# Prelude projections on one numbered chunk order, with the values path moved into the query staging buffer

A Trainium2 kernel in raw Bass, reviewed for correctness before it was run.

## The reference

~~~python
import numpy as np
import jax
import jax.numpy as jnp
def _softmax(x, axis=-1):
    return jax.nn.softmax(x, axis=axis)
def _gelu(x):
    return jax.nn.gelu(x, approximate=True)
def _silu(x):
    return jax.nn.silu(x)
def _sigmoid(x):
    return jax.nn.sigmoid(x)
def _layernorm(x, axis=-1, eps=1e-05):
    m = jnp.mean(x, axis=axis, keepdims=True)
    v = jnp.var(x, axis=axis, keepdims=True)
    return (x - m) / jnp.sqrt(v + eps)
def _scatter_add(tgt, idx, src, axis=0):
    return tgt.at[idx].add(src)
def _segment_sum(src, seg, n):
    return jax.ops.segment_sum(src, seg, n)
kernel_name = 'mk_lm_tower_d1_tok_ids1024_r4_5ae3b3'
def setup_inputs(seed: int=0):
    np.random.seed(seed)
    _w = jnp.asarray
    def _rec_inputs():
        import jax
        import jax.numpy as jnp
        _rk = jax.random.key(seed)
        x = jax.random.randint(jax.random.fold_in(_rk, 1), (2, 2048), 0, 24991, jnp.int32)
        return x
    x = _rec_inputs()
    def _L0_tok_setup():
        import jax, jax.numpy as jnp
        import numpy as np
        V, R, D = (25000, 64, 256)
        B, S = (8, 512)
        key = jax.random.key(seed)
        k1, k2, k3, k4 = jax.random.split(key, 4)
        input_ids = jax.random.randint(k1, (B, S), 0, V, dtype=jnp.int64 if jax.config.jax_enable_x64 else jnp.int32)
        U = jax.random.normal(k2, (V, R), dtype=jnp.float32)
        s = jax.random.uniform(k3, (R,), dtype=jnp.float32)
        Vt = jax.random.normal(k4, (R, D), dtype=jnp.float32)
        return {'input': input_ids, 'U': U, 's': s, 'Vt': Vt}
    _L0_tok_all = _L0_tok_setup()
    _L0_tok_in = {k: v for k, v in _L0_tok_all.items() if k in ('U', 's', 'Vt')}
    del _L0_tok_all
    def _L0_attn_setup():
        import jax, jax.numpy as jnp
        import numpy as np
        B, S, H, NH = (1, 1024, 256, 16)
        DH = H // NH
        def _split_heads(x):
            b, s, h = x.shape
            return jnp.transpose(x.reshape(b, s, NH, DH), (0, 2, 1, 3))
        key = jax.random.key(seed)
        ks = jax.random.split(key, 9)
        sc = 0.02
        return {'queries': jax.random.normal(ks[0], (B, S, H), jnp.float32), 'keys': jax.random.normal(ks[1], (B, S, H), jnp.float32), 'values': jax.random.normal(ks[2], (B, S, H), jnp.float32), 'Wq_w': jax.random.normal(ks[3], (H, H), jnp.float32) * sc, 'Wq_b': jax.random.normal(ks[4], (H,), jnp.float32) * sc, 'Wk_w': jax.random.normal(ks[5], (H, H), jnp.float32) * sc, 'Wk_b': jax.random.normal(ks[6], (H,), jnp.float32) * sc, 'Wv_w': jax.random.normal(ks[7], (H, H), jnp.float32) * sc, 'Wv_b': jax.random.normal(ks[8], (H,), jnp.float32) * sc}
    _L0_attn_all = _L0_attn_setup()
    _L0_attn_in = {k: v for k, v in _L0_attn_all.items() if k in ('keys', 'values', 'Wq_w', 'Wq_b', 'Wk_w', 'Wk_b', 'Wv_w', 'Wv_b')}
    del _L0_attn_all
    def _L0_ffn_setup():
        import jax, jax.numpy as jnp
        import numpy as np
        H = 256
        E = 8
        B, S = (4, 512)
        key = jax.random.key(seed)
        k1, k2, k3, k4 = jax.random.split(key, 4)
        x = jax.random.normal(k1, (B, S, H), dtype=jnp.float32)
        wg = jax.random.normal(k2, (H, E), dtype=jnp.float32) * 0.02
        W = jax.random.normal(k3, (E, H, H), dtype=jnp.float32) * 0.02
        b = jax.random.normal(k4, (E, H), dtype=jnp.float32) * 0.02
        return {'x': x, 'wg': wg, 'W': W, 'b': b}
    _L0_ffn_all = _L0_ffn_setup()
    _L0_ffn_in = {k: v for k, v in _L0_ffn_all.items() if k in ('wg', 'W', 'b')}
    del _L0_ffn_all
    return {'x': x, 'L0_tok_U': _L0_tok_in['U'], 'L0_tok_s': _L0_tok_in['s'], 'L0_tok_Vt': _L0_tok_in['Vt'], 'L0_attn_keys': _L0_attn_in['keys'], 'L0_attn_values': _L0_attn_in['values'], 'L0_attn_Wq_w': _L0_attn_in['Wq_w'], 'L0_attn_Wq_b': _L0_attn_in['Wq_b'], 'L0_attn_Wk_w': _L0_attn_in['Wk_w'], 'L0_attn_Wk_b': _L0_attn_in['Wk_b'], 'L0_attn_Wv_w': _L0_attn_in['Wv_w'], 'L0_attn_Wv_b': _L0_attn_in['Wv_b'], 'L0_ffn_wg': _L0_ffn_in['wg'], 'L0_ffn_W': _L0_ffn_in['W'], 'L0_ffn_b': _L0_ffn_in['b']}
def reference(x, L0_tok_U, L0_tok_s, L0_tok_Vt, L0_attn_keys, L0_attn_values, L0_attn_Wq_w, L0_attn_Wq_b, L0_attn_Wk_w, L0_attn_Wk_b, L0_attn_Wv_w, L0_attn_Wv_b, L0_ffn_wg, L0_ffn_W, L0_ffn_b):
    import jax
    import jax.numpy as jnp
    def _L0_tok_ref(input, U, s, Vt):
        import jax, jax.numpy as jnp
        import numpy as np
        V, R, D = (25000, 64, 256)
        B, S = (8, 512)
        weight = U * s @ Vt
        return weight[input]
    def _L0_attn_ref(queries, keys, values, Wq_w, Wq_b, Wk_w, Wk_b, Wv_w, Wv_b):
        import jax, jax.numpy as jnp
        import numpy as np
        B, S, H, NH = (1, 1024, 256, 16)
        DH = H // NH
        def _split_heads(x):
            b, s, h = x.shape
            return jnp.transpose(x.reshape(b, s, NH, DH), (0, 2, 1, 3))
        q = jax.nn.relu(queries @ Wq_w.T + Wq_b)
        k = jax.nn.relu(keys @ Wk_w.T + Wk_b)
        v = jax.nn.relu(values @ Wv_w.T + Wv_b)
        qh, kh, vh = (_split_heads(q), _split_heads(k), _split_heads(v))
        score = jnp.einsum('bhsd,bhtd->bhst', qh, kh) / jnp.sqrt(jnp.float32(DH))
        attn = jax.nn.softmax(score, axis=-1)
        a = jnp.einsum('bhst,bhtd->bhsd', attn, vh)
        a = jnp.transpose(a, (0, 1, 3, 2)).reshape(q.shape[0], q.shape[1], q.shape[2])
        return a + queries
    def _L0_ffn_ref(x, wg, W, b):
        import jax, jax.numpy as jnp
        import numpy as np
        H = 256
        E = 8
        B, S = (4, 512)
        Bb, Ss, Hh = x.shape
        Ee = wg.shape[1]
        T = Bb * Ss
        C = T // Ee
        xt = x.reshape(T, Hh)
        logits = xt @ wg
        probs = jax.nn.softmax(logits, axis=-1)
        idx = jnp.argmax(probs, axis=-1)
        mask = jax.nn.one_hot(idx, Ee, dtype=xt.dtype)
        locations = jnp.cumsum(mask, axis=0) - mask
        mask = mask * (locations < C).astype(xt.dtype)
        gate = jnp.sum(probs * mask, axis=-1)
        loc_s = jnp.sum(locations * mask, axis=-1).astype(jnp.int32)
        loc_oh = jax.nn.one_hot(loc_s, C, dtype=xt.dtype)
        dispatch = mask[:, :, None] * loc_oh[:, None, :]
        combine = gate[:, None, None] * dispatch
        exp_in = jnp.einsum('tec,th->ech', dispatch, xt)
        exp_out = jnp.einsum('ech,efh->ecf', exp_in, W) + b[:, None, :]
        out = jnp.einsum('tec,ecf->tf', combine, exp_out)
        return out.reshape(Bb, Ss, Hh)
    h = _L0_tok_ref(x, L0_tok_U, L0_tok_s, L0_tok_Vt)
    h = h + _L0_attn_ref(_layernorm(h, axis=-1), L0_attn_keys, L0_attn_values, L0_attn_Wq_w, L0_attn_Wq_b, L0_attn_Wk_w, L0_attn_Wk_b, L0_attn_Wv_w, L0_attn_Wv_b)
    h = h + _L0_ffn_ref(_layernorm(h, axis=-1), L0_ffn_wg, L0_ffn_W, L0_ffn_b)
    return h
_drawn_inputs = setup_inputs
def setup_inputs(seed=0):
    import zlib
    import numpy as np
    out = dict(_drawn_inputs(seed))
    spreads = {}
    factors = {'L0_attn_keys': 8.0,
     'L0_attn_values': 8.0,
     'L0_attn_Wq_w': 8.0,
     'L0_attn_Wq_b': 8.0,
     'L0_attn_Wk_w': 8.0,
     'L0_attn_Wk_b': 31.036,
     'L0_attn_Wv_w': 8.0,
     'L0_attn_Wv_b': 58.866,
     'L0_ffn_wg': 5.753,
     'L0_ffn_W': 5.506,
     'L0_ffn_b': 64.0}
    for name, (base, spread) in spreads.items():
        noise = np.random.default_rng([zlib.crc32(name.encode()), seed]).standard_normal(out[name].shape)
        drawn = base * np.exp(spread * noise) if base else spread * noise
        out[name] = jnp.asarray(drawn.astype(out[name].dtype))
    for name, factor in factors.items():
        out[name] = (out[name] * factor).astype(out[name].dtype)
    return out
~~~

## The kernel before

This version passed the check below.

Parts that the change does not touch are left out, as marked.

~~~python
from contextlib import ExitStack
import concourse.bass as bass
import numpy as np
from concourse import mybir
from concourse.bass import ds
ALU = mybir.AluOpType
ACT = mybir.ActivationFunctionType
AX = mybir.AxisListType
F32 = mybir.dt.float32
BF16 = mybir.dt.bfloat16
I32 = mybir.dt.int32
P = 128
V, R = 25000, 64
H = 256
KC = H // P
B, S, T = 2, 2048, 1024
NH = 16
DH = H // NH
HG = 4
NG = NH // HG
SB = 512
NSB = S // SB
NBLK = B * NG * NSB
TT = T // P
J = 8
TG = P * J
NTG = B * S // TG
E = 8
CAP = B * S // E
EPS = 1e-5
SCALE = float(DH) ** -0.5
PIECES = (0, 0, 0, 1, 1, 2)
KPIECES = (0, 1, 2, 0, 1, 0)
KR = 16 * len(PIECES)
AHEAD = 13
PAY = 2 * H + 2
LAST = NBLK * TT
RING = 4
ONE_ONE = float(np.array([0x3F803F80], np.uint32).view(np.float32)[0])
# ... lines 40 to 49 left out
def build(nc, x, U, s_rank, Vt, keys, values, Wq_w, Wq_b, Wk_w, Wk_b, Wv_w, Wv_b, wg, We, be, out):
    with ExitStack() as ctx:
        def sb(name, shape, dt=F32):
            return ctx.enter_context(nc.sbuf_tensor(name, shape, dt))
        def sem(name):
            return ctx.enter_context(nc.semaphore(name))
        q_dram = nc.dram_tensor("q_dram", (3, NBLK, HG * DH, SB), BF16).ap()
        k_dram = nc.dram_tensor("k_dram", (3, H, T), BF16).ap()
        a_dram = nc.dram_tensor("a_dram", (NBLK, P, SB), F32).ap()
        xd_dram = nc.dram_tensor("xd_dram", (E * CAP, PAY), F32).ap()
        rd_dram = nc.dram_tensor("rd_dram", (NBLK, HG, SB), F32).ap()
# ... lines 61 to 124 left out
               for a in (pay_area, probs_area) for n in range(2)]
        x_load = [p[:, 0:HG] for p in pay]
        ZERO_PARTS = 16
        zeros = pay_area[:, 0:E * CAP // ZERO_PARTS // P * PAY]
        gemb = pay_area[:, HG * PAY:HG * PAY + NTG * J * R].rearrange("p (g j r) -> p g j r", g=NTG, j=J)
        keys_in = y_v
        q32 = [q32_v, r_v]
        pieces = [early[:, 4608:7680], pay_area[:, 2 * HG * PAY:2 * HG * PAY + 3072]]
        pieces = [a.bitcast(BF16).rearrange("p (r c t) -> p r c t", r=3, c=KC) for a in pieces]
        SLOT = (0, 1, 0, 1, 0)
        values_in = gemb.rearrange("p g j r -> p (g j r)").rearrange("p (j h) -> p j h", j=J)
        num = [early[:, 0:2048], early[:, 2048:4096]]
        rden = early[:, 4096:4608]
        rdb = [early[:, 4608:6656], vaug[:, 0:2].rearrange("p a b -> p (a b)")]
        y2T = [a.rearrange("p (k t) -> p k t", k=KC) for a in
               [rdb[0]] + 3 * [vaug[:, 2:4].rearrange("p a b -> p (a b)")]]
        xe_T = [vaug[:, 2 + n].rearrange("p (c t) -> p c t", c=KC) for n in range(2)]
        we_load = kst32[:, 0:4096].rearrange("p (e c h) -> p e c h", e=E, c=KC)
        we_T = kst32[:, 4096:8192].rearrange("p (e n) -> p e n", e=E)
        flat = res[:, :, :].rearrange("p g n -> p (g n)")
        y_out = flat[:, 0:4096].rearrange("p (e n h) -> p e n h", e=4, n=HG)
        y_sum = flat[:, 4096:6144].rearrange("p (e n h) -> p e n h", e=2, n=HG)
        bb = flat[:, 6144:7168].rearrange("p (e h) -> p e h", e=4)
        we_now = flat[:, 7168:8192].rearrange("p (e n) -> p e n", e=2)
        ps = ctx.enter_context(nc.psum_tensor("ps", [P, 8, 512], F32))
        MAX_BANK, PV_BANK = 3, 7
        EXP_BANK = (0, 1, 2, 1)
        EXP_BACK = (4, 2, 4, 2)
        names = """w_loaded c_loaded s_loaded keys_loaded values_loaded idx_loaded const_made wT_ready wT_kept
            rows_gathered0 rows_gathered1 rows_gathered2 rows_gathered3 uT_ready uT_kept emb_ready
            prelude_rstd y_ready res_made turned turned_kept projected projected_kept q_split pieces_stored
            k_stacked ones_set ones_row_set ones_made n_chain q_stored0 q_stored1 q_stored2 q_stored3
            q_loaded va_loaded vb_loaded scores_ready exp_done pv_done max_ready max_done max_chain
            mpc_ready mrow_ready m_loaded acc_ready acc_stored
            zeroed att_loaded0 att_loaded1 att_loaded2 att_loaded3 t_chain y2_ready tT_ready tT_kept lg_ready
            lg_shifted ex_ready cnt_ready pre_ready sidx_ready scattered x_loaded0 x_loaded1 x_loaded2 x_loaded3
            xT_ready xT_kept e_ready0 e_ready1 y_free0 y_free1 e_chain y_chain y_out_ready we_kept
            out_stored0 out_stored1 out_stored2 out_stored3 base_stored den_loaded we_loaded rden_ready rden_stored
            h2_ready num_scaled weT_ready weT_kept rstd_ready zset p_chain ohs sp_go pool_go pe_go dve_go""".split()
        sm = {n: sem(n) for n in names}
# ... lines 165 to 168 left out
        def _(sp):
            sp.dma_start(idx[:, :].rearrange("p (b h j) -> p b h j", b=B, j=J),
                         x.rearrange("b (h p j) -> p b h j", p=P, j=J)).then_inc(sm["idx_loaded"], 16)
            for n, w in ((1, Wk_w), (0, Wq_w), (2, Wv_w)):
                sp.dma_start(wload[:, n], w.rearrange("(c p) h -> p c h", p=P)).then_inc(sm["w_loaded"], 16)
            sp.dma_start(srank[:, :], s_rank.rearrange("(r o) -> r o", o=1), allow_slow_non_contiguous=True).then_inc(sm["s_loaded"], 16)
            sp.dma_start(vt[:, :], Vt).then_inc(sm["s_loaded"], 16)
            sp.dma_start(keys_in, keys.rearrange("o (n p) h -> p (o n) h", p=P)).then_inc(sm["keys_loaded"], 16)
            sp.dma_start(bq[:, :], Wq_b.rearrange("(c p) -> p c", p=P), allow_slow_non_contiguous=True).then_inc(sm["c_loaded"], 16)
            sp.dma_start(bk[:, :], Wk_b.rearrange("(c p) -> p c", p=P), allow_slow_non_contiguous=True).then_inc(sm["c_loaded"], 16)
            sp.dma_start(bv[:, :], Wv_b.rearrange("(o h) -> o h", o=1)).then_inc(sm["c_loaded"], 16)
            sp.dma_start(wgs[:, :, :], wg.rearrange("(c p) e -> p c e", p=P)).then_inc(sm["c_loaded"], 16)
            sp.wait_ge(sm["q_split"], 1)
            for r in range(3):
                sp.dma_start(k_dram[r].rearrange("(c p) t -> p c t", p=P), pieces[0][:, r]).then_inc(sm["pieces_stored"], 16)
            sp.wait_ge(sm["pieces_stored"], 48)
            for r, pc in enumerate(KPIECES):
                sp.dma_start(kst[16 * r:16 * r + 16, :].rearrange("p (h t) -> p h t", h=NH),
                             k_dram[pc].rearrange("(h i) t -> i h t", i=DH)).then_inc(sm["k_stacked"], 16)
            def store_q(g):
                sp.wait_ge(sm["q_split"], g + 2)
                for r in range(3):
                    for c in range(KC):
# ... lines 192 to 196 left out
            def load_q(i):
                for r, pc in enumerate(PIECES):
                    sp.dma_start(qst[16 * r:16 * r + 16, ds(i % 4, 1)].rearrange("p o j s -> p (o j) s"),
                                 q_dram[pc, ds(i, 1)].rearrange("o (j i) s -> (o i) j s", i=DH)
                                 ).then_inc(sm["q_loaded"], 16)
            def load_v(i, half):
                n = HALF_V
                sp.dma_start(vblk[:, 4 * half:4 * half + 4].rearrange("p t j c -> p (t j c)"),
                             vaug[:, ds((i // NSB) % NG, 1), half * n:(half + 1) * n].rearrange("p o n -> p (o n)")
                             ).then_inc(sm["vb_loaded" if half else "va_loaded"], 16)
            def load_m(i):
                sp.wait_ge(sm["mrow_ready"], i + 1)
                for c in range(2):
                    row = qst[KR + c:KR + c + 1, ds(i % 4, 1)].rearrange("p o j (t q s) -> p (o j t) q s", q=4, s=32)
                    for q in range(4):
                        sp.dma_start(row[:, :, q, :], mrow[32 * q + 16 * c:32 * q + 16 * c + 16, :]
                                     ).then_inc(sm["m_loaded"], 16)
            HALF_V = 4 * HG * 32
            store_q(0)
            store_q(1)
            sp.wait_ge(sm["uT_ready"], 2 * NTG)
            sp.dma_start(values_in, values.rearrange("o (n p) h -> p (o n) h", p=P)).then_inc(sm["values_loaded"], 16)
            for g in range(2):
                sp.wait_ge(sm[f"q_stored{g}"], 12 * 16)
            for i in range(3):
                load_q(i)
                if i < 2:
                    sp.wait_ge(sm["q_loaded"], 96 * (i + 1))
            store_q(2)
            store_q(3)
            sp.wait_ge(sm["ones_row_set"], 1)
            sp.wait_ge(sm["projected_kept"], 24)
            load_v(0, 0)
            for g in range(2, NTG):
                sp.wait_ge(sm[f"q_stored{g}"], 12 * 16)
            load_m(0)
            def store_acc(i):
                sp.wait_ge(sm["acc_ready"], i + 1)
                sp.dma_start(a_dram[ds(i, 1)].rearrange("o p s -> (o p) s"),
                             acc[:, ds(i % 2, 1)].rearrange("p o s -> p (o s)")).then_inc(sm["acc_stored"], 16)
            def block_sp(i, first=False, more_q=True, more=True, mid=None, end=None):
                sp.wait_ge(sm["pv_done"], TT * i)
                load_v(i, 1)
                if not first:
                    store_acc(i - 1)
                if more_q:
                    sp.wait_ge(sm["scores_ready"], HG * TT * i)
                    sp.wait_ge(sm["q_loaded"], 96 * (i + 3))
                    load_q(i + 3)
                if more:
                    load_m(i + 1)
                    if mid:
                        mid()
                    sp.wait_ge(sm["pv_done"], TT * i + 4)
                    load_v(i + 1, 0)
                if end:
# ... lines 253 to 331 left out
        def _(pool):
# ... lines 333 to 366 left out
            for g in range(NTG):
                pool.wait_ge(sm["sidx_ready"], g + 1)
                for j in range(J):
                    pool.indirect_dma_start(
                        xd_dram, bass.IndirectOffsetOnAxis(ap=sidx[:, g, j:j + 1], axis=0), pay[g][:, j], None,
                        bounds_check=E * CAP - 1, oob_is_err=False).then_inc(sm["scattered"], 16)
            pool.wait_ge(sm["base_stored"], 16 * NTG)
            with pool.Fori(0, E // 4) as u:
                for par in range(4):
                    pool.wait_ge(sm["y_out_ready"], 4 * u + par + 1)
                    stand(pool, "pool_go")
                    for n in range(4):
                        pool.indirect_dma_start(
                            out, bass.IndirectOffsetOnAxis(ap=oidx[:, par, n:n + 1], axis=0), y_out[:, par, n], None,
                            bounds_check=B * S - 1, oob_is_err=False).then_inc(sm[f"out_stored{par}"], 16)
            for par in range(4):
                pool.wait_ge(sm[f"out_stored{par}"], 16 * E)
        @block.tensor
        def _(pe):
            pe.wait_ge(sm["w_loaded"], 48)
            pe.wait_ge(sm["const_made"], 1)
            for n, w in enumerate((1, 0, 2)):
                for k in range(KC):
                    for c in range(KC):
                        mm = pe.transpose(ps[:, n, (k * KC + c) * P:(k * KC + c + 1) * P],
                                          wload[:, w, c, k * P:(k + 1) * P], ident[:, :])
                mm.then_inc(sm["wT_ready"], 1)
            def turn_rows(st, src):
                for m in range(4):
                    k, q = m // 2, m % 2
                    if m >= 2:
                        pe.wait_ge(sm["turned_kept"], 4 * st + m - 1)
                    elif st:
                        pe.wait_ge(sm["projected_kept"], 4 * (st - 1) + m + 3)
                    for n in range(4):
                        mm = pe.transpose(ps[:, 6 + m % 2, n * P:(n + 1) * P], src[:, 4 * q + n, k * P:(k + 1) * P], ident[:, :])
                    mm.then_inc(sm["turned"], 1)
            def project(st, w):
                pe.wait_ge(sm["turned_kept"], 4 * st + 4)
                for m in range(4):
                    if m >= 2:
                        pe.wait_ge(sm["projected_kept"], 4 * st + m - 1)
                    c, n = m // 2, m % 2
                    for k in range(KC):
                        mm = pe.matmul(ps[:, 6 + m % 2, :], wT[:, w, k, c * P:(c + 1) * P],
                                       yT_v[:, k, n * 512:(n + 1) * 512], start=(k == 0), stop=(k == 1))
                    mm.then_inc(sm["projected"], 1)
            V_STAGE = NTG + 1
            def values_step(step):
                m = step % 4
                if step == 0:
                    pe.wait_ge(sm["values_loaded"], 16)
                    pe.wait_ge(sm["c_loaded"], 4 * 16)
                    pe.wait_ge(sm["ones_made"], 1)
                if step == 4:
                    pe.wait_ge(sm["turned_kept"], 4 * V_STAGE + 4)
                if m >= 2:
                    pe.wait_ge(sm["turned_kept" if step < 4 else "projected_kept"], 4 * V_STAGE + m - 1)
                if step < 4:
                    k, q = m // 2, m % 2
                    for n in range(4):
                        mm = pe.transpose(ps[:, m % 2, n * P:(n + 1) * P], values_in[:, 4 * q + n, k * P:(k + 1) * P], ident[:, :])
                    mm.then_inc(sm["turned"], 1)
                else:
                    for u in range(2):
                        n, o = 2 * m + u, ps[:, m % 2, u * H:(u + 1) * H]
                        for k in range(KC):
                            pe.matmul(o, yT_v[:, k, n * P:(n + 1) * P], wT[:, 2, k, :], start=(k == 0), stop=False)
                        mm = pe.matmul(o, ones[0:1, :], bv[:, :], start=False, stop=True)
                    mm.then_inc(sm["projected"], 1)
            def embed(g):
                pe.wait_ge(sm[f"rows_gathered{g}"], 16 * J)
                if g == 0:
                    pe.wait_ge(sm["wT_kept"], 3)
                for q in range(2):
                    for n in range(4):
                        mm = pe.transpose(ps[0:R, q, n * P:(n + 1) * P], gemb[:, g, 4 * q + n, :], ident[:, :])
                    mm.then_inc(sm["uT_ready"], 1)
                pe.wait_ge(sm["uT_kept"], 2 * g + 2)
                if g:
                    pe.wait_ge(sm["res_made"], g)
                for j in range(J):
                    mm = pe.matmul(ps[:, 2 + j // 2, (j % 2) * H:(j % 2 + 1) * H], uT[:, j * P:(j + 1) * P], vt[:, :],
                                   start=True, stop=True)
                mm.then_inc(sm["emb_ready"], 1)
            def token_group(g):
                pe.wait_ge(sm["y_ready"], g + 1)
                turn_rows(g + 1, y_v)
                project(g + 1, 0)
            pe.wait_ge(sm["s_loaded"], 32)
            embed(0)
            pe.wait_ge(sm["keys_loaded"], 16)
            turn_rows(0, keys_in)
            project(0, 1)
            for g in range(1, NTG):
                embed(g)
                token_group(g - 1)
            token_group(NTG - 1)
            for step in range(4):
                values_step(step)
            pe.wait_ge(sm["k_stacked"], 6 * 16)
            pe.wait_ge(sm["ones_row_set"], 1)
            pe.wait_ge(sm["res_made"], NTG)
            pe.wait_ge(sm["projected_kept"], 4 * (NTG + 1))
            pe.wait_ge(sm["const_made"], 1)
            def maximum(m, t, gi, u):
                if t == 0 and u == 0:
                    pe.wait_ge(sm["q_loaded"], 96 * (m + 1))
                hg = (m // NSB) % NG
                j, half, st = 2 * (t % 2) + u // 2, u % 2, t // 2
                if u % 2 == 0 and not (isinstance(gi, int) and gi == 0):
                    pe.wait_ge(sm["max_done"], 2 * gi + u // 2 - 1)
                mm = pe.matmul(ps[:, MAX_BANK + u, :],
                          qst[0:KR, ds(m % 4, 1), j, st * P:(st + 1) * P].rearrange("p o s -> p (o s)"),
                          kst[0:KR, ds((hg * HG + j) * T + half * 512, 512)],
                          start=True, stop=True)
                if u % 2:
                    mm.then_inc(sm["max_ready"], 1)
            def score(i, t, j):
                hg = (i // NSB) % NG
# ... lines 487 to 489 left out
                pe.matmul(ps[:, EXP_BANK[j], :], kst[0:KR + 2, ds((hg * HG + j) * T + t * P, P)],
                          qst[0:KR + 2, ds(i % 4, 1), j, :].rearrange("p o s -> p (o s)"),
                          start=True, stop=True).then_inc(sm["scores_ready"], 1)
            def pv(i, t):
                pe.wait_ge(sm["exp_done"], HG * (TT * i + t + 1))
                if t == 0:
                    pe.wait_ge(sm["va_loaded"], 16 * (i + 1))
# ... lines 497 to 499 left out
                for j in range(HG):
                    mm = pe.matmul(ps[32 * j:32 * j + 32, PV_BANK, :], vblk[:, t, j, :],
                                   probs[:, 2 * (t % RING) + j // 2, (j % 2) * SB:(j % 2 + 1) * SB],
                                   start=(t == 0), stop=(t == TT - 1))
                mm.then_inc(sm["pv_done"], 1)
            def block_pe(i, first=False, ahead=TT, extra={}):
                pe.wait_ge(sm["m_loaded"], 128 * (i + 1))
                for t in range(TT):
# ... lines 508 to 514 left out
                            if t:
                                pv(i, t - 1)
                            elif not first:
                                pv(i - 1, TT - 1)
                        elif t < ahead:
                            maximum(i + far // TT, far % TT, TT * i + far, int(step[1]))
            for gi in range(AHEAD):
                for u in range(4):
                    maximum(gi // TT, gi % TT, gi, u)
                if gi % 2 and gi < 8:
                    values_step(4 + gi // 2)
            pe.wait_ge(sm["projected_kept"], 4 * V_STAGE + 4)
            block_pe(0, first=True)
            with pe.Fori(0, (NBLK - 4) // 2) as u:
                for par in range(2):
                    block_pe(2 * u + par + 1)
            block_pe(NBLK - 3)
            block_pe(NBLK - 2, ahead=2 * TT - AHEAD)
            TURN_BANK = ((3, 4, 5, 6), (0, 1, 2, 4), (3, 5, 6, 7), (0, 1, 2, 4))
            def turn_y2(g):
                pe.wait_ge(sm["y2_ready"], g + 1)
                for k in range(KC):
                    for q in range(2):
                        for n in range(4):
                            mm = pe.transpose(ps[:, TURN_BANK[g][2 * k + q], n * P:(n + 1) * P],
                                              pay[g][:, 4 * q + n, k * P:(k + 1) * P], ident[:, :])
                        mm.then_inc(sm["tT_ready"], 1)
            def logits(g):
                pe.wait_ge(sm["tT_kept"], 4 * g + 4)
                for j in range(J):
                    for k in range(KC):
                        mm = pe.matmul(ps[:, TURN_BANK[g][0], j * E:(j + 1) * E], y2T[g][:, k, j * P:(j + 1) * P], wgs[:, k, :],
                                       start=(k == 0), stop=(k == 1))
                mm.then_inc(sm["lg_ready"], 1)
            def prefix(g):
                pe.wait_ge(sm["cnt_ready"], g + 1)
                bank = TURN_BANK[g][0]
                pe.matmul(ps[:, bank, 64:64 + E], upper[:, :], cnt[:, :], start=True, stop=True)
                pe.matmul(ps[:, bank, 80:80 + E], ones[:, :], cnt[:, :], start=True, stop=True).then_inc(sm["pre_ready"], 1)
            def turn_we(experts):
                for e in experts:
                    if e >= 3:
                        pe.wait_ge(sm["weT_kept"], e - 2)
                    for k in range(KC):
                        for c in range(KC):
                            mm = pe.transpose(ps[:, 5 + e % 3, (k * KC + c) * P:(k * KC + c + 1) * P],
                                              we_load[:, e, c, k * P:(k + 1) * P], ident[:, :])
                    mm.then_inc(sm["weT_ready"], 1)
            def last_maxima():
                pe.wait_ge(sm["max_done"], 2 * LAST)
                turn_y2(0)
            block_pe(NBLK - 1, ahead=0, extra={1: last_maxima, 4: lambda: logits(0), 7: lambda: prefix(0)})
            pv(NBLK - 1, TT - 1)
            pe.wait_ge(sm["exp_done"], HG * TT * NBLK)
            turn_y2(1)
            logits(1)
# ... lines 571 to 584 left out
            pe.wait_ge(sm["weT_kept"], E)
            pe.wait_ge(sm["sidx_ready"], NTG)
            with pe.Fori(0, E // 4) as u:
                for par in range(4):
                    e, half = 4 * u + par, par % 2
                    pe.wait_ge(sm[f"y_free{half}"], 2 * u + par // 2 + 1)
                    pe.wait_ge(sm[f"x_loaded{par}"], 32 * u + 32)
                    for k in range(KC):
                        for n in range(4):
                            mm = pe.transpose(ps[:, 2 * half + k, n * P:(n + 1) * P], x_load[par][:, n, k * P:(k + 1) * P],
                                              ident[:, :])
                        mm.then_inc(sm["xT_ready"], 1)
                    pe.wait_ge(sm["we_kept"], e + 1)
                    pe.wait_ge(sm["xT_kept"], 2 * e + 2)
                    for n in range(4):
                        o = ps[:, 4 + 2 * half + n // 2, (n % 2) * H:(n % 2 + 1) * H]
                        for k in range(KC):
                            mm = pe.matmul(o, xe_T[half][:, k, n * P:(n + 1) * P], we_now[:, half, k * H:(k + 1) * H],
                                           start=(k == 0), stop=(k == 1))
                        if n % 2:
                            mm.then_inc(sm[f"e_ready{half}"], 1)
        @block.scalar
        def _(act):
            def keep_turned(st):
                if st:
                    act.wait_ge(sm["projected"], 4 * st)
                for m in range(4):
                    act.wait_ge(sm["turned"], 4 * st + m + 1)
                    act.activation(yT_dst(st, m), ps_turned(st, m), ACT.Copy).then_inc(sm["turned_kept"], 1)
            def yT_dst(st, m):
                k, q = m // 2, m % 2
                if st in (0, NTG + 1):
                    return yT_v[:, k, q * 512:(q + 1) * 512]
                return yT_v[:, k].rearrange("p (t j) -> p j t", j=J)[:, 4 * q:4 * q + 4]
            def ps_turned(st, m):
                if st in (0, NTG + 1):
                    return ps[:, (m % 2) if st else 6 + m % 2, :]
                return ps[:, 6 + m % 2, :].rearrange("p (j t) -> p j t", j=4)
            def keep_projected(st, bias, chunks=range(4)):
                if st > 1 and chunks[0] == 0:
                    act.wait_ge(sm["q_split"], st - 1)
                    if st == 2:
                        act.wait_ge(sm["pieces_stored"], 48)
                    else:
                        act.wait_ge(sm[f"q_stored{st - 3}"], 12 * 16)
                for m in chunks:
                    c, n = m // 2, m % 2
                    act.wait_ge(sm["projected"], 4 * st + m + 1)
                    act.activation(q32[SLOT[st]][:, c, n * 512:(n + 1) * 512], ps[:, 6 + m % 2, :], ACT.Relu, bias=bias[:, c:c + 1])
                    act.activation(pieces[SLOT[st]][:, 0, c, n * 512:(n + 1) * 512], ps[:, 6 + m % 2, :], ACT.Relu,
                                   bias=bias[:, c:c + 1]).then_inc(sm["projected_kept"], 1)
            def keep_v():
                act.wait_ge(sm["ones_set"], 1)
                for m in range(4):
                    act.wait_ge(sm["projected"], 4 * (NTG + 1) + m + 1)
                    for u in range(2):
                        dst = vaug[:, :, :].rearrange("p g (t j c) -> p g t j c", t=TT, j=HG)[:, :, 2 * m + u, :, 0:DH]
                        ins = act.activation(dst, ps[:, m % 2, u * H:(u + 1) * H].rearrange("p (g j c) -> p g j c", g=NG, j=HG),
                                             ACT.Relu)
                    ins.then_inc(sm["projected_kept"], 1)
            def keep_u(g):
                if g:
                    act.wait_ge(sm["emb_ready"], g)
                for q in range(2):
                    act.wait_ge(sm["uT_ready"], 2 * g + q + 1)
                    act.activation(uT[:, q * 512:(q + 1) * 512], ps[0:R, q, :], ACT.Identity, scale=srank[:, 0:1]
                                   ).then_inc(sm["uT_kept"], 1)
            def norm_rows(g):
                act.wait_ge(sm["prelude_rstd"], g + 1)
                act.wait_ge(sm["turned"], 4 * (g + 1))
                for j in range(J):
                    ins = act.activation(y_v[:, j, :], ps[:, 2 + j // 2, (j % 2) * H:(j % 2 + 1) * H], ACT.Identity,
                                         bias=nmr[:, g % 2, j:j + 1], scale=rstd[:, g % 2, j:j + 1])
                ins.then_inc(sm["y_ready"], 1)
            act.wait_ge(sm["s_loaded"], 32)
            for g in range(NTG):
                keep_u(g)
                if g == 0:
                    act.wait_ge(sm["c_loaded"], 4 * 16)
                keep_turned(g)
                keep_projected(g, bq if g else bk, range(0, 2))
                norm_rows(g)
                keep_projected(g, bq if g else bk, range(2, 4))
            keep_turned(NTG)
            keep_projected(NTG, bq)
            keep_turned(NTG + 1)
            keep_v()
            act.wait_ge(sm["q_split"], NTG + 1)
            def exps(i, t):
                for j in range(HG):
                    act.wait_ge(sm["scores_ready"], HG * (TT * i + t) + j + 1)
                    if not (isinstance(i, int) and i == 0 and t < RING) and j == 0:
                        act.wait_ge(sm["pv_done"], TT * i + t - RING + 1)
                    act.activation(probs[:, 2 * (t % RING) + j // 2, (j % 2) * SB:(j % 2 + 1) * SB],
                                   ps[:, EXP_BANK[j], :], ACT.Exp, scale=SCALE).then_inc(sm["exp_done"], 1)
                    if j == HG - 2 and t == 0 and isinstance(i, int) and i == NBLK - 1:
                        keep_acc(i - 1)
            def keep_acc(i):
                act.wait_ge(sm["pv_done"], TT * (i + 1))
                act.wait_ge(sm["acc_ready"], i)
                if not (isinstance(i, int) and i < 2):
# ... lines 686 to 704 left out
            def norm_act(g):
                act.wait_ge(sm["rstd_ready"], g + 1)
                for j in range(J):
                    ins = act.activation(pay[g][:, j, 0:H], pay[g][:, j, H:2 * H], ACT.Identity,
                                         bias=nmr[:, g % 2, j:j + 1], scale=rstd[:, g % 2, j:j + 1])
                ins.then_inc(sm["y2_ready"], 1)
            def keep_y2(g):
                act.wait_ge(sm["lg_ready"], g)
                for n in range(4):
                    act.wait_ge(sm["tT_ready"], 4 * g + n + 1)
                    act.activation(y2T[g][:, n // 2, (n % 2) * 512:(n % 2 + 1) * 512], ps[:, ((0, 1, 2, 4), (3, 5, 6, 7))[g == 2][n], :],
                                   ACT.Copy).then_inc(sm["tT_kept"], 1)
            def keep_we(experts):
                for e in experts:
                    act.wait_ge(sm["weT_ready"], e + 1)
                    act.activation(we_T[:, e], ps[:, 5 + e % 3], ACT.Copy).then_inc(sm["weT_kept"], 1)
            keep_y2(1)
            shares(1)
# ... lines 723 to 730 left out
            with act.Fori(0, E // 4) as u:
                for par in range(4):
                    e, half = 4 * u + par, par % 2
                    act.wait_ge(sm[f"y_free{half}"], 2 * u + par // 2 + 1)
                    act.activation(we_now[:, half], we_T[:, ds(e, 1)].rearrange("p o n -> p (o n)"), ACT.Copy
                                   ).then_inc(sm["we_kept"], 1)
                    for k in range(KC):
                        act.wait_ge(sm["xT_ready"], 2 * e + k + 1)
                        act.activation(xe_T[half][:, k], ps[:, 2 * half + k], ACT.Copy).then_inc(sm["xT_kept"], 1)
        @block.vector
        def _(dve):
            dve.memset(ones[:, :], 1.0).then_inc(sm["ones_made"], 1)
            for w in range(3):
                dve.wait_ge(sm["wT_ready"], w + 1)
                dve.tensor_copy(wT[:, (1, 0, 2)[w]].rearrange("p c h -> p (c h)"), ps[:, w, :]).then_inc(sm["wT_kept"], 1)
            dve.memset(vaug[:, :, :], 1.0).then_inc(sm["ones_set"], 1)
            dve.memset(base[:, :], 0.0).then_inc(sm["ones_made"], 1)
            early_chain = Chain(dve, sm["n_chain"])
            def rsqrt_steps(link, rstd):
                link(dve.tensor_scalar(std[:, :], mv[:, :, 1], EPS, None, ALU.add))
                link(dve.tensor_scalar(ri[:, :], std[:, :].bitcast(I32), 1, None, ALU.arith_shift_right))
                link(dve.tensor_scalar(rstd.bitcast(I32), ri[:, :], -1.0, float(0x5f3759df), ALU.mult, ALU.add))
                for _ in range(3):
                    link(dve.tensor_tensor(rt[:, :], rstd, rstd, ALU.mult))
                    link(dve.tensor_tensor(rt[:, :], rt[:, :], std[:, :], ALU.mult))
                    link(dve.tensor_scalar(rt[:, :], rt[:, :], -0.5, 1.5, ALU.mult, ALU.add))
                    link(dve.tensor_tensor(rstd, rstd, rt[:, :], ALU.mult))
            def split(st):
                dve.wait_ge(sm["projected_kept"], 4 * st + 4)
                v, pc = q32[SLOT[st]], pieces[SLOT[st]]
                early_chain.link(dve.tensor_tensor(v, v, pc[:, 0], ALU.subtract))
                early_chain.link(dve.tensor_copy(pc[:, 1], v))
                dve.tensor_tensor(pc[:, 2], v, pc[:, 1], ALU.subtract).then_inc(sm["q_split"], 1)
            def row_statistics(g):
                dve.wait_ge(sm["emb_ready"], g + 1)
                for j in range(J):
                    early_chain.mark(dve.bn_stats(stats[:, j, :], ps[:, 2 + j // 2, (j % 2) * H:(j % 2 + 1) * H]))
                dve.wait_ge(sm["n_chain"], early_chain.n)
# ... lines 769 to 772 left out
                dve.scalar_tensor_tensor(out=nmr[:, g % 2], in0=mv[:, :, 0], scalar=-1.0, in1=rstd[:, g % 2],
                                         op0=ALU.mult, op1=ALU.mult).then_inc(sm["prelude_rstd"], 1)
                dve.wait_ge(sm["prelude_rstd"], g + 1)
            def add_rows(g):
                dve.wait_ge(sm["y_ready"], g + 1)
                dve.tensor_tensor(res[:, g], ps[:, 2:6, :].rearrange("p b n -> p (b n)"), y_v.rearrange("p j h -> p (j h)"),
                                  ALU.add).then_inc(sm["res_made"], 1)
            row_statistics(0)
            dve.memset(zeros, 0.0).then_inc(sm["zset"], 1)
# ... lines 782 to 788 left out
            def negate(m, u):
                mxm = mx[:, ds(m % 2, 1), :].rearrange("p o c -> p (o c)")
                if u == 0:
                    dve.wait_ge(sm["max_done"], 2 * TT * (m + 1))
                    dve.tensor_scalar(mpc[:, 0:16], mxm, -1.0, None, ALU.mult).then_inc(sm["max_chain"], 1)
                elif u == 1:
# ... lines 795 to 802 left out
            KEEP_T, KEEP_BACK = AHEAD % TT, AHEAD // TT + 1
            def keep_acc_dve(i):
                dve.wait_ge(sm["pv_done"], TT * (i + 1))
                if not (isinstance(i, int) and i < 2):
                    dve.wait_ge(sm["acc_stored"], 16 * (i - 1))
                dve.tensor_copy(acc[:, ds(i % 2, 1)].rearrange("p o s -> p (o s)"), ps[:, PV_BANK, :]
                                ).then_inc(sm["acc_ready"], 1)
            def block_dve(m, first=False, after=None):
                for t in range(TT):
                    for u in range(2):
                        col = 4 * (2 * (t % 2) + u) + t // 2
                        dve.wait_ge(sm["max_ready"], 2 * (TT * m + t) + u + 1)
                        dve.tensor_reduce(mx[:, ds(m % 2, 1), col:col + 1].rearrange("p o c -> p (o c)"),
                                          ps[:, MAX_BANK + 2 * u:MAX_BANK + 2 * u + 2, :].rearrange("p b n -> p (b n)"),
# ... lines 817 to 877 left out
            TURN_BANK = ((3, 4, 5, 6), (0, 1, 2, 4), (3, 5, 6, 7), (0, 1, 2, 4))
# ... lines 879 to 968 left out
_INS = ['x', 'L0_tok_U', 'L0_tok_s', 'L0_tok_Vt', 'L0_attn_keys', 'L0_attn_values', 'L0_attn_Wq_w', 'L0_attn_Wq_b',
        'L0_attn_Wk_w', 'L0_attn_Wk_b', 'L0_attn_Wv_w', 'L0_attn_Wv_b', 'L0_ffn_wg', 'L0_ffn_W', 'L0_ffn_b']
def kernel(**inputs):
# ... lines 972 to 977 left out
    for name in _INS:
        a = _np.ascontiguousarray(inputs[name])
        arrays[f"in_{name}"] = a
        args.append(nc.dram_tensor(f"in_{name}", a.shape, _mybir.dt.from_np(a.dtype), kind="ExternalInput").ap())
    args.append(nc.dram_tensor("out_h", (B * S, H), _mybir.dt.float32, kind="ExternalOutput").ap())
# ... lines 983 to 986 left out
~~~

## The change

The change puts the `turn_rows` transposes and the projections of the prelude (keys, values and four token groups) into one list, `ORDER`. The chunks alternate between PSUM banks 6 and 7, and two semaphores, `chunk_ready` and `chunk_kept`, replace the four per-stage ones. The values are loaded at the start into the still idle `qst` buffer and transposed into its other half. One quarter of the value projection then follows each token group, so no values work remains among the first attention maxima.

~~~diff
--- before.py
+++ after.py
@@ -130,10 +130,17 @@
         keys_in = y_v
         q32 = [q32_v, r_v]
         pieces = [early[:, 4608:7680], pay_area[:, 2 * HG * PAY:2 * HG * PAY + 3072]]
         pieces = [a.bitcast(BF16).rearrange("p (r c t) -> p r c t", r=3, c=KC) for a in pieces]
+        KEYS, VALUES = 0, NTG + 1
+        ORDER = [(a, KEYS, m) for a in "tp" for m in range(4)] + [("t", VALUES, m) for m in range(4)]
+        for g in range(NTG):
+            ORDER += [(a, g + 1, m) for a in "tp" for m in range(4)] + [("p", VALUES, g)]
+        CHUNK = {c: n for n, c in enumerate(ORDER)}
         SLOT = (0, 1, 0, 1, 0)
-        values_in = gemb.rearrange("p g j r -> p (g j r)").rearrange("p (j h) -> p j h", j=J)
+        qst32 = qst[:, :, :, :].rearrange("p a j s -> p (a j s)").bitcast(F32)
+        values_in = qst32[:, 0:2048].rearrange("p (j h) -> p j h", j=J)
+        vT = qst32[:, 2048:4096].rearrange("p (k t) -> p k t", k=KC)
         num = [early[:, 0:2048], early[:, 2048:4096]]
         rden = early[:, 4096:4608]
         rdb = [early[:, 4608:6656], vaug[:, 0:2].rearrange("p a b -> p (a b)")]
         y2T = [a.rearrange("p (k t) -> p k t", k=KC) for a in
@@ -151,9 +158,9 @@
         EXP_BANK = (0, 1, 2, 1)
         EXP_BACK = (4, 2, 4, 2)
         names = """w_loaded c_loaded s_loaded keys_loaded values_loaded idx_loaded const_made wT_ready wT_kept
             rows_gathered0 rows_gathered1 rows_gathered2 rows_gathered3 uT_ready uT_kept emb_ready
-            prelude_rstd y_ready res_made turned turned_kept projected projected_kept q_split pieces_stored
+            prelude_rstd y_ready res_made chunk_ready chunk_kept q_split pieces_stored
             k_stacked ones_set ones_row_set ones_made n_chain q_stored0 q_stored1 q_stored2 q_stored3
             q_loaded va_loaded vb_loaded scores_ready exp_done pv_done max_ready max_done max_chain
             mpc_ready mrow_ready m_loaded acc_ready acc_stored
             zeroed att_loaded0 att_loaded1 att_loaded2 att_loaded3 t_chain y2_ready tT_ready tT_kept lg_ready
@@ -177,8 +184,9 @@
             sp.dma_start(bq[:, :], Wq_b.rearrange("(c p) -> p c", p=P), allow_slow_non_contiguous=True).then_inc(sm["c_loaded"], 16)
             sp.dma_start(bk[:, :], Wk_b.rearrange("(c p) -> p c", p=P), allow_slow_non_contiguous=True).then_inc(sm["c_loaded"], 16)
             sp.dma_start(bv[:, :], Wv_b.rearrange("(o h) -> o h", o=1)).then_inc(sm["c_loaded"], 16)
             sp.dma_start(wgs[:, :, :], wg.rearrange("(c p) e -> p c e", p=P)).then_inc(sm["c_loaded"], 16)
+            sp.dma_start(values_in, values.rearrange("o (n p) h -> p (o n) h", p=P)).then_inc(sm["values_loaded"], 16)
             sp.wait_ge(sm["q_split"], 1)
             for r in range(3):
                 sp.dma_start(k_dram[r].rearrange("(c p) t -> p c t", p=P), pieces[0][:, r]).then_inc(sm["pieces_stored"], 16)
             sp.wait_ge(sm["pieces_stored"], 48)
@@ -213,20 +221,19 @@
                                      ).then_inc(sm["m_loaded"], 16)
             HALF_V = 4 * HG * 32
             store_q(0)
             store_q(1)
-            sp.wait_ge(sm["uT_ready"], 2 * NTG)
-            sp.dma_start(values_in, values.rearrange("o (n p) h -> p (o n) h", p=P)).then_inc(sm["values_loaded"], 16)
             for g in range(2):
                 sp.wait_ge(sm[f"q_stored{g}"], 12 * 16)
             for i in range(3):
+                if i == 2:
+                    sp.wait_ge(sm["chunk_kept"], len(ORDER))
                 load_q(i)
                 if i < 2:
                     sp.wait_ge(sm["q_loaded"], 96 * (i + 1))
             store_q(2)
             store_q(3)
             sp.wait_ge(sm["ones_row_set"], 1)
-            sp.wait_ge(sm["projected_kept"], 24)
             load_v(0, 0)
             for g in range(2, NTG):
                 sp.wait_ge(sm[f"q_stored{g}"], 12 * 16)
             load_m(0)
@@ -392,49 +399,34 @@
                                           wload[:, w, c, k * P:(k + 1) * P], ident[:, :])
                 mm.then_inc(sm["wT_ready"], 1)
             def turn_rows(st, src):
                 for m in range(4):
+                    n = CHUNK["t", st, m]
                     k, q = m // 2, m % 2
-                    if m >= 2:
-                        pe.wait_ge(sm["turned_kept"], 4 * st + m - 1)
-                    elif st:
-                        pe.wait_ge(sm["projected_kept"], 4 * (st - 1) + m + 3)
-                    for n in range(4):
-                        mm = pe.transpose(ps[:, 6 + m % 2, n * P:(n + 1) * P], src[:, 4 * q + n, k * P:(k + 1) * P], ident[:, :])
-                    mm.then_inc(sm["turned"], 1)
+                    if n >= 2:
+                        pe.wait_ge(sm["chunk_kept"], n - 1)
+                    for r in range(4):
+                        mm = pe.transpose(ps[:, 6 + n % 2, r * P:(r + 1) * P], src[:, 4 * q + r, k * P:(k + 1) * P], ident[:, :])
+                    mm.then_inc(sm["chunk_ready"], 1)
             def project(st, w):
-                pe.wait_ge(sm["turned_kept"], 4 * st + 4)
+                pe.wait_ge(sm["chunk_kept"], CHUNK["t", st, 3] + 1)
                 for m in range(4):
-                    if m >= 2:
-                        pe.wait_ge(sm["projected_kept"], 4 * st + m - 1)
-                    c, n = m // 2, m % 2
+                    n = CHUNK["p", st, m]
+                    pe.wait_ge(sm["chunk_kept"], n - 1)
+                    c, half = m // 2, m % 2
                     for k in range(KC):
-                        mm = pe.matmul(ps[:, 6 + m % 2, :], wT[:, w, k, c * P:(c + 1) * P],
-                                       yT_v[:, k, n * 512:(n + 1) * 512], start=(k == 0), stop=(k == 1))
-                    mm.then_inc(sm["projected"], 1)
-            V_STAGE = NTG + 1
-            def values_step(step):
-                m = step % 4
-                if step == 0:
-                    pe.wait_ge(sm["values_loaded"], 16)
-                    pe.wait_ge(sm["c_loaded"], 4 * 16)
-                    pe.wait_ge(sm["ones_made"], 1)
-                if step == 4:
-                    pe.wait_ge(sm["turned_kept"], 4 * V_STAGE + 4)
-                if m >= 2:
-                    pe.wait_ge(sm["turned_kept" if step < 4 else "projected_kept"], 4 * V_STAGE + m - 1)
-                if step < 4:
-                    k, q = m // 2, m % 2
-                    for n in range(4):
-                        mm = pe.transpose(ps[:, m % 2, n * P:(n + 1) * P], values_in[:, 4 * q + n, k * P:(k + 1) * P], ident[:, :])
-                    mm.then_inc(sm["turned"], 1)
-                else:
-                    for u in range(2):
-                        n, o = 2 * m + u, ps[:, m % 2, u * H:(u + 1) * H]
-                        for k in range(KC):
-                            pe.matmul(o, yT_v[:, k, n * P:(n + 1) * P], wT[:, 2, k, :], start=(k == 0), stop=False)
-                        mm = pe.matmul(o, ones[0:1, :], bv[:, :], start=False, stop=True)
-                    mm.then_inc(sm["projected"], 1)
+                        mm = pe.matmul(ps[:, 6 + n % 2, :], wT[:, w, k, c * P:(c + 1) * P],
+                                       yT_v[:, k, half * 512:(half + 1) * 512], start=(k == 0), stop=(k == 1))
+                    mm.then_inc(sm["chunk_ready"], 1)
+            def project_v(m):
+                n = CHUNK["p", VALUES, m]
+                pe.wait_ge(sm["chunk_kept"], n - 1)
+                for u in range(2):
+                    t0, o = (2 * m + u) * P, ps[:, 6 + n % 2, u * H:(u + 1) * H]
+                    for k in range(KC):
+                        pe.matmul(o, vT[:, k, t0:t0 + P], wT[:, 2, k, :], start=(k == 0), stop=False)
+                    mm = pe.matmul(o, ones[0:1, :], bv[:, :], start=False, stop=True)
+                mm.then_inc(sm["chunk_ready"], 1)
             def embed(g):
                 pe.wait_ge(sm[f"rows_gathered{g}"], 16 * J)
                 if g == 0:
                     pe.wait_ge(sm["wT_kept"], 3)
@@ -452,23 +444,26 @@
             def token_group(g):
                 pe.wait_ge(sm["y_ready"], g + 1)
                 turn_rows(g + 1, y_v)
                 project(g + 1, 0)
+                project_v(g)
             pe.wait_ge(sm["s_loaded"], 32)
             embed(0)
             pe.wait_ge(sm["keys_loaded"], 16)
             turn_rows(0, keys_in)
             project(0, 1)
+            pe.wait_ge(sm["values_loaded"], 16)
+            turn_rows(VALUES, values_in)
+            pe.wait_ge(sm["c_loaded"], 4 * 16)
+            pe.wait_ge(sm["ones_made"], 1)
             for g in range(1, NTG):
                 embed(g)
                 token_group(g - 1)
             token_group(NTG - 1)
-            for step in range(4):
-                values_step(step)
             pe.wait_ge(sm["k_stacked"], 6 * 16)
             pe.wait_ge(sm["ones_row_set"], 1)
             pe.wait_ge(sm["res_made"], NTG)
-            pe.wait_ge(sm["projected_kept"], 4 * (NTG + 1))
+            pe.wait_ge(sm["chunk_kept"], len(ORDER))
             pe.wait_ge(sm["const_made"], 1)
             def maximum(m, t, gi, u):
                 if t == 0 and u == 0:
                     pe.wait_ge(sm["q_loaded"], 96 * (m + 1))
@@ -520,11 +515,8 @@
                             maximum(i + far // TT, far % TT, TT * i + far, int(step[1]))
             for gi in range(AHEAD):
                 for u in range(4):
                     maximum(gi // TT, gi % TT, gi, u)
-                if gi % 2 and gi < 8:
-                    values_step(4 + gi // 2)
-            pe.wait_ge(sm["projected_kept"], 4 * V_STAGE + 4)
             block_pe(0, first=True)
             with pe.Fori(0, (NBLK - 4) // 2) as u:
                 for par in range(2):
                     block_pe(2 * u + par + 1)
@@ -605,44 +597,41 @@
                             mm.then_inc(sm[f"e_ready{half}"], 1)
         @block.scalar
         def _(act):
             def keep_turned(st):
-                if st:
-                    act.wait_ge(sm["projected"], 4 * st)
                 for m in range(4):
-                    act.wait_ge(sm["turned"], 4 * st + m + 1)
-                    act.activation(yT_dst(st, m), ps_turned(st, m), ACT.Copy).then_inc(sm["turned_kept"], 1)
+                    act.wait_ge(sm["chunk_ready"], CHUNK["t", st, m] + 1)
+                    act.activation(yT_dst(st, m), ps_turned(st, m), ACT.Copy).then_inc(sm["chunk_kept"], 1)
             def yT_dst(st, m):
                 k, q = m // 2, m % 2
-                if st in (0, NTG + 1):
-                    return yT_v[:, k, q * 512:(q + 1) * 512]
+                if st in (KEYS, VALUES):
+                    return (vT if st else yT_v)[:, k, q * 512:(q + 1) * 512]
                 return yT_v[:, k].rearrange("p (t j) -> p j t", j=J)[:, 4 * q:4 * q + 4]
             def ps_turned(st, m):
-                if st in (0, NTG + 1):
-                    return ps[:, (m % 2) if st else 6 + m % 2, :]
-                return ps[:, 6 + m % 2, :].rearrange("p (j t) -> p j t", j=4)
+                src = ps[:, 6 + CHUNK["t", st, m] % 2, :]
+                return src if st in (KEYS, VALUES) else src.rearrange("p (j t) -> p j t", j=4)
             def keep_projected(st, bias, chunks=range(4)):
                 if st > 1 and chunks[0] == 0:
                     act.wait_ge(sm["q_split"], st - 1)
                     if st == 2:
                         act.wait_ge(sm["pieces_stored"], 48)
                     else:
                         act.wait_ge(sm[f"q_stored{st - 3}"], 12 * 16)
                 for m in chunks:
-                    c, n = m // 2, m % 2
-                    act.wait_ge(sm["projected"], 4 * st + m + 1)
-                    act.activation(q32[SLOT[st]][:, c, n * 512:(n + 1) * 512], ps[:, 6 + m % 2, :], ACT.Relu, bias=bias[:, c:c + 1])
-                    act.activation(pieces[SLOT[st]][:, 0, c, n * 512:(n + 1) * 512], ps[:, 6 + m % 2, :], ACT.Relu,
-                                   bias=bias[:, c:c + 1]).then_inc(sm["projected_kept"], 1)
-            def keep_v():
-                act.wait_ge(sm["ones_set"], 1)
-                for m in range(4):
-                    act.wait_ge(sm["projected"], 4 * (NTG + 1) + m + 1)
-                    for u in range(2):
-                        dst = vaug[:, :, :].rearrange("p g (t j c) -> p g t j c", t=TT, j=HG)[:, :, 2 * m + u, :, 0:DH]
-                        ins = act.activation(dst, ps[:, m % 2, u * H:(u + 1) * H].rearrange("p (g j c) -> p g j c", g=NG, j=HG),
-                                             ACT.Relu)
-                    ins.then_inc(sm["projected_kept"], 1)
+                    c, half, chunk = m // 2, m % 2, CHUNK["p", st, m]
+                    act.wait_ge(sm["chunk_ready"], chunk + 1)
+                    src = ps[:, 6 + chunk % 2, :]
+                    act.activation(q32[SLOT[st]][:, c, half * 512:(half + 1) * 512], src, ACT.Relu, bias=bias[:, c:c + 1])
+                    act.activation(pieces[SLOT[st]][:, 0, c, half * 512:(half + 1) * 512], src, ACT.Relu, bias=bias[:, c:c + 1]
+                                   ).then_inc(sm["chunk_kept"], 1)
+            def keep_v(m):
+                chunk = CHUNK["p", VALUES, m]
+                act.wait_ge(sm["chunk_ready"], chunk + 1)
+                for u in range(2):
+                    dst = vaug[:, :, :].rearrange("p g (t j c) -> p g t j c", t=TT, j=HG)[:, :, 2 * m + u, :, 0:DH]
+                    ins = act.activation(dst, ps[:, 6 + chunk % 2, u * H:(u + 1) * H].rearrange("p (g j c) -> p g j c", g=NG, j=HG),
+                                         ACT.Relu)
+                ins.then_inc(sm["chunk_kept"], 1)
             def keep_u(g):
                 if g:
                     act.wait_ge(sm["emb_ready"], g)
                 for q in range(2):
@@ -650,9 +639,9 @@
                     act.activation(uT[:, q * 512:(q + 1) * 512], ps[0:R, q, :], ACT.Identity, scale=srank[:, 0:1]
                                    ).then_inc(sm["uT_kept"], 1)
             def norm_rows(g):
                 act.wait_ge(sm["prelude_rstd"], g + 1)
-                act.wait_ge(sm["turned"], 4 * (g + 1))
+                act.wait_ge(sm["chunk_ready"], CHUNK["t", g, 3] + 1)
                 for j in range(J):
                     ins = act.activation(y_v[:, j, :], ps[:, 2 + j // 2, (j % 2) * H:(j % 2 + 1) * H], ACT.Identity,
                                          bias=nmr[:, g % 2, j:j + 1], scale=rstd[:, g % 2, j:j + 1])
                 ins.then_inc(sm["y_ready"], 1)
@@ -664,12 +653,16 @@
                 keep_turned(g)
                 keep_projected(g, bq if g else bk, range(0, 2))
                 norm_rows(g)
                 keep_projected(g, bq if g else bk, range(2, 4))
+                if g:
+                    keep_v(g - 1)
+                else:
+                    keep_turned(VALUES)
+                    act.wait_ge(sm["ones_set"], 1)
             keep_turned(NTG)
             keep_projected(NTG, bq)
-            keep_turned(NTG + 1)
-            keep_v()
+            keep_v(NTG - 1)
             act.wait_ge(sm["q_split"], NTG + 1)
             def exps(i, t):
                 for j in range(HG):
                     act.wait_ge(sm["scores_ready"], HG * (TT * i + t) + j + 1)
@@ -755,9 +748,9 @@
                     link(dve.tensor_tensor(rt[:, :], rt[:, :], std[:, :], ALU.mult))
                     link(dve.tensor_scalar(rt[:, :], rt[:, :], -0.5, 1.5, ALU.mult, ALU.add))
                     link(dve.tensor_tensor(rstd, rstd, rt[:, :], ALU.mult))
             def split(st):
-                dve.wait_ge(sm["projected_kept"], 4 * st + 4)
+                dve.wait_ge(sm["chunk_kept"], CHUNK["p", st, 3] + 1)
                 v, pc = q32[SLOT[st]], pieces[SLOT[st]]
                 early_chain.link(dve.tensor_tensor(v, v, pc[:, 0], ALU.subtract))
                 early_chain.link(dve.tensor_copy(pc[:, 1], v))
                 dve.tensor_tensor(pc[:, 2], v, pc[:, 1], ALU.subtract).then_inc(sm["q_split"], 1)
~~~

## The check

The check is the build for the chip, then a run in the instruction-level simulator with its race detector on. The run must end, and the outputs must be finite and agree with the reference within bounds. The ways it can end:

A. it passes
B. a data race: two accesses to the same memory (SBUF, PSUM or DRAM) that nothing orders, a PSUM bank conflict among them
C. a semaphore race: a wait that different increments can meet, or an increment or clear that is not ordered with a wait and can change what the wait sees
D. deadlock or hang: instructions wait on each other for ever, whether the build finds the cycle, the simulator stops, or the run times out
E. NaN or inf turns up in an output or on the way
F. wrong values: finite, but they differ from the reference by more than the check allows
G. a read of memory that was never written or still holds another tile's data, or an access out of bounds
H. the build refuses the kernel: no space, an operand or instruction that the hardware rules do not allow, or a check of the builder such as low-precision accumulation
I. the chip stops the program with an error

## The review, before the run

**Order of the chunks.** `ORDER` has 48 entries: keys t 0–3 and p 4–7, values t 8–11, then nine per group, with the value projections at 20, 29, 38 and 47.
- PE issues `turn_rows(0)`, `project(0, 1)`, `turn_rows(VALUES)`, then `turn_rows(g + 1)`, `project(g + 1, 0)`, `project_v(g)` for each group. That is the list order.
- ACT runs `keep_turned(0)`, `keep_projected(0)`, `keep_turned(VALUES)`, then for each stage `keep_turned`, `keep_projected`, `keep_v(g - 1)`. It ends with `keep_v(NTG - 1)`. The order is the same.
- Only PE increments `chunk_ready` and only ACT increments `chunk_kept`, so each count names one chunk.

**Banks 6 and 7.** Chunk n reuses the bank of chunk n-2, and `wait_ge(chunk_kept, n - 1)` means chunk n-2 is kept. Chunk 20 waits for 19, so chunk 18 is out of bank 6. ACT reads with the same parity. Maxima use banks 3–6 and pv uses bank 7; both come after `chunk_kept >= 48`. Banks 0 and 1 are no longer used for values, and banks 2–5 keep the `res_made` wait.

**yT_v.** The wait on `projected` in `keep_turned` is gone. ACT has already waited for the last projection chunk of stage st-1 inside `keep_projected`, so PE's reads are over. `project` waits for all four transposed chunks. `vT` is separate and is complete at chunk 11, long before chunk 20.

**qst reuse.** This is the most dangerous area.
- One slot is 4·512 bf16, or 1024 fp32. `values_in` therefore covers slots 0–1 and `vT` covers slots 2–3.
- `load_q(0)` and `load_q(1)` overwrite `values_in`. SP has waited for `q_split >= 2`, and `split(1)` waits for `chunk_kept >= 20`. That lies beyond chunk 11, so the transposes have finished.
- `load_q(2)` overwrites the first half of `vT`. SP waits for `chunk_kept >= len(ORDER)`, so chunk 47 has been read. `load_q(3)` and `load_m` come later on SP.
- The first values DMA has no wait. That is safe only if nothing in the prelude lives in `qst`. No visible line shows an alias.

**Deadlock.** SP now waits for 48 chunks before `store_q(2)` and `store_q(3)`. Among the query stores, ACT's stages 3 and 4 need only `q_stored0` and `q_stored1` (`st - 3`), which come from stores issued earlier. Stage 2 needs `pieces_stored`, also earlier.
- `norm_rows(1)` sits between chunks 17 and 18. It needs `prelude_rstd` 2, hence `emb_ready` 2, which PE issues before chunk 12.
- `embed(g)` needs `keep_u(g)`, which follows `keep_v(g - 2)` or the kept values transposes. PE has issued all of those by then.

**vaug.** ACT waits for `ones_set` before the first `keep_v`. `load_v(0, 0)` lost its own wait, but SP has already passed `chunk_kept >= 48`, which covers all four `keep_v` calls.

**Other waits.**
- `split(st)` waits for `CHUNK["p", st, 3] + 1`, giving 8, 20, 29, 38 and 47; these are correct.
- PE waits for `c_loaded` 64 and `ones_made` before the bias matmul.
- In `project_v`, the second `start=True` in a bank comes after the first half is complete, so cleared written-bits harm nothing.

**Layout and numerics.** Token order in `vT` is q·512 + r·128 + p, and `t0 = (2m + u)·P` matches the destination index. The arithmetic is the same as before. The fp32 leftovers in `qst` are never read as bf16: maxima read rows below `KR`, which are reloaded, and rows 96–97 wait for `m_loaded`.

**Least trust.** The allocation of `qst` is not shown. With `KR + 2` partitions instead of 128, the values DMA would not fit its shape and the build would refuse it. A left-out line that still names a removed semaphore would also stop the build. `kst`, indexed in the same `0:KR` style, serves as a full-height buffer through `kst32`, so 128 partitions is likely.

Chances: A 0.88, B 0.04, C 0.01, D 0.02, E 0.005, F 0.01, G 0.005, H 0.03, I 0.00.

Forecast: A.

## The result

The version passed the check.

## Which parts matter

Each of these was run through the same check:

- the change without its part at lines 181 to 222 (from `sp.wait_ge(sm["q_split"], 1)`) of the kernel before: deadlocked ("DeadlockException: Deadlock detected! / simulate(): machine quiescent with 21 timeline(s) still parked — deadlock: /   core 0 I-1109: parked on SemWait { wait: SyncWait { sync_type: semaphore, id: 104, ant_name: Some("values_loaded"), wait_mode: sem_ge_imm, wait_value: Some(16), wait_reg: None }, receive_overhead_ns: 12 }")

## Why

**Place of the values DMA.** One run decides this. The part that was left out covers three edits: the early values DMA, the removal of the old `uT_ready` wait with its DMA, and the new wait before `load_q(2)`. Without them the run deadlocked, with a timeline parked on `values_loaded` for 16.

Code order explains it:
- PE runs `project(0, 1)`, then waits `sm["values_loaded"], 16`, and only then issues chunk 8.
- In the old SP order, `store_q(0)` comes before the values DMA, and it first waits for `q_split` 2.
- `q_split` 2 comes from `split(1)`, which waits for `chunk_kept` 20.
- Chunks 8 to 19 are behind PE's own wait.

PE therefore waits for a DMA that SP can reach only after PE moves on. In the version that passed, SP issues the DMA before its first wait, so `values_loaded` depends on no other engine.

**qst used twice.** `values_in` fills slots 0 and 1 of `qst`, and `vT` fills slots 2 and 3. Before `load_q(0)` SP has passed `store_q(1)`, hence `q_split` 3, hence `chunk_kept` 29. The values transposes are chunks 8 to 11.

That count does not protect `vT`, because `project_v(1)`, `project_v(2)` and `project_v(3)` are chunks 29, 38 and 47, and a count of 29 covers only chunks 0 to 28. `load_q(2)` overwrites slot 2, which is `vT[:, 0]`. The guard is `sp.wait_ge(sm["chunk_kept"], len(ORDER))`, placed where `i == 2`. Without that line alone, q pieces could replace partitions 0 to 95 of `vT[:, 0]` while PE still needs them (not run). The run with the part left out also lacked this guard, but it stopped earlier, so it does not test it.

**The late SP wait.** `store_q(2)` and `store_q(3)` now come after all 48 chunks. Among the query stores, ACT's stages 3 and 4 wait only for those counted by `q_stored0` and `q_stored1` (`st - 3`), which were issued earlier. Had stage 4 needed `q_stored2`, ACT and SP would wait on each other (not run).

**Banks 6 and 7.** From chunk 2 on, chunk n waits for `chunk_kept` n - 1, so chunk n-2 has left the bank. Each group adds nine chunks, so the parity changes from group to group. Stage 2 starts at chunk 21, in bank 7. With the old `m % 2` it would take bank 6, where chunk 20 may still be being read (not run).

**y_v.** `norm_rows(g)` waits for `CHUNK["t", g, 3] + 1`, which is 16 for g = 1. The old count, `4 * (g + 1)`, would be 8. That count alone would not hold ACT until the stage's transposes had read `y_v`, but `keep_turned(1)`, earlier in ACT's program, has already waited for 16, so this wait repeats an order that is there without it (not run).

**vaug.** `load_v(0, 0)` lost its wait on `projected_kept`. SP has already passed 48 chunks, which include all four `keep_v` calls. The memset of `vaug` to 1.0 is ordered by ACT's wait on `ones_set`, before the first `keep_v`.

**Not settled.** Apart from the run above, no run left a guard out. The chunk waits, the bank parity and the `vT` guard rest on reading the code and on the clean run with the race detector. Whether the new order is faster is not shown.

## On a chip

No run on a chip is shown, so real timing and any gain in speed stay open. The Trainium skill's PSUM page says that two engines on one bank and quadrant at once raise a collision error; by the code, banks 6 and 7 are handed between PE and ACT by increments attached to the matmuls, transposes and activations themselves, the form that page asks for.

## The review in hindsight

The forecast was right. What decided it was numbering all 48 chunks in PE's order and in ACT's and finding the two equal, then setting each wait against those numbers, above all `load_q(2)` against chunk 47.

There is one real gap. The deadlock section treats the later SP wait and the `embed` waits, but it does not ask why the values DMA has to stand before `store_q(0)`. It looks at that DMA for a possible alias and for the height of its buffer. The run with the part left out shows that its place is what keeps the program alive: behind `store_q(0)`, PE would hold the chunks that SP needs.

A smaller point: before `load_q(0)` the review quotes `q_split >= 2`, but `store_q(1)` has already required 3. The conclusion does not change. The doubts about the height of `qst` and about leftover semaphore names are closed by the build and the run.

## What to carry to other kernels

When a consumer moves earlier in one engine's program, check that the DMA feeding it is issued before any wait that depends on work behind that consumer; here the old place of the DMA deadlocked. When idle memory is borrowed for a second use, list the last reader of each slot and set it against the count held at the first overwrite, because different slots may need different waits. When several stages share two alternating PSUM banks, derive bank and wait from one running index, since the Trainium skill's PSUM page makes an overlap of two engines on one bank and quadrant a hardware error.
